# A change to a kernel

A Trainium2 kernel in Tile for eight cores. Each change is traced through the code before it is run; then its result is given, and at the end why.

## The inputs

From the reference program:

~~~python
kernel_name = 'mk_adaln_d1_jaxref_r4_f38356'
_drawn_inputs = setup_float32
def setup_float32(seed: int=0):
    np.random.seed(seed)
    _w = jnp.asarray
    def _L0_attn_setup():
        import jax, jax.numpy as jnp
        import numpy as np
        HEADS = 16
        DIM_HEAD = 64
        SCALE = DIM_HEAD ** (-0.5)
        key = jax.random.key(0)
        k1, k2, k3 = jax.random.split(key, 3)
        B, N, D = (4, 1024, 256)
        inner = HEADS * DIM_HEAD
        x = jax.random.normal(k1, (B, N, D), dtype=jnp.float32)
        w_qkv = jax.random.normal(k2, (D, 3 * inner), dtype=jnp.float32) * D ** (-0.5)
        w_out = jax.random.normal(k3, (inner, D), dtype=jnp.float32) * inner ** (-0.5)
        b_out = jnp.zeros((D,), dtype=jnp.float32)
        return {'x': x, 'w_qkv': w_qkv, 'w_out': w_out, 'b_out': b_out}
    _L0_attn_in = _L0_attn_setup()
    def _L0_ffn_setup():
        import jax, jax.numpy as jnp
        import numpy as np
        B, S, F, E, K = (4, 256, 256, 8, 2)
        H = 4 * F
        key = jax.random.key(0)
        ks = jax.random.split(key, 7)
        def xavier(k, shape):
            fan_in, fan_out = (shape[-2], shape[-1])
            scale = jnp.sqrt(6.0 / (fan_in + fan_out))
            return jax.random.uniform(k, shape, jnp.float32, -scale, scale)
        return {'x': jax.random.normal(ks[0], (B, S, F), jnp.float32), 'Wg': xavier(ks[1], (F, E)), 'bg': jnp.zeros((E,), jnp.float32), 'W1': xavier(ks[2], (E, F, H)), 'b1': jnp.zeros((E, H), jnp.float32), 'W2': xavier(ks[3], (E, H, F)), 'b2': jnp.zeros((E, F), jnp.float32)}
    _L0_ffn_in = _L0_ffn_setup()
    _L0_c = _w((lambda *s: np.random.randn(*s).astype(np.float32) * 0.05)(1, 256))
    _L0_wmod = _w((lambda *s: np.random.randn(*s).astype(np.float32) * 0.05)(256, 6 * 256) * 256 ** (-0.5))
    _d = {'L0_attn_x': _L0_attn_in['x'], 'L0_attn_w_qkv': _L0_attn_in['w_qkv'], 'L0_attn_w_out': _L0_attn_in['w_out'], 'L0_attn_b_out': _L0_attn_in['b_out'], 'L0_ffn_Wg': _L0_ffn_in['Wg'], 'L0_ffn_bg': _L0_ffn_in['bg'], 'L0_ffn_W1': _L0_ffn_in['W1'], 'L0_ffn_b1': _L0_ffn_in['b1'], 'L0_ffn_W2': _L0_ffn_in['W2'], 'L0_ffn_b2': _L0_ffn_in['b2'], 'L0_c': _L0_c, 'L0_wmod': _L0_wmod}
    _x0 = _d['L0_attn_x']
    _d['L0_attn_x'] = jax.random.normal(jax.random.fold_in(jax.random.key(0), 1), (1, 4096, 256), dtype=_x0.dtype)
    del _x0
    return _d
def setup_float32(seed=0):
    import zlib
    import numpy as np
    out = dict(_drawn_inputs(seed))
    spreads = {'L0_attn_b_out': (0.0, 0.32),
     'L0_ffn_bg': (0.0, 0.504),
     'L0_ffn_b1': (0.0, 0.512),
     'L0_ffn_b2': (0.0, 0.417)}
    factors = {}
    for name, (base, spread) in spreads.items():
        noise = np.random.default_rng([zlib.crc32(name.encode()), seed]).standard_normal(out[name].shape)
        drawn = base * np.exp(spread * noise) if base else spread * noise
        out[name] = jnp.asarray(drawn.astype(out[name].dtype))
    for name, factor in factors.items():
        out[name] = (out[name] * factor).astype(out[name].dtype)
    return out
def setup_inputs():
    return {k: jnp.asarray(v).astype(jnp.bfloat16) for k, v in setup_float32(0).items()}
~~~

## The kernel

This version passes the check below.

~~~python
import concourse.bass as bass
import concourse.mybir as mybir
BF = mybir.dt.bfloat16
F32 = mybir.dt.float32
ALU = mybir.AluOpType
ACT = mybir.ActivationFunctionType
AX = mybir.AxisListType
def input_shard_spec():
    return {"L0_attn_x": (None, ("core_a", "core_b", "hbm"), None)}
def kernel(tc, ins, outs):
    nc = tc.nc
    V, S, T, G, SY = nc.vector, nc.scalar, nc.tensor, nc.gpsimd, nc.sync
    x, wqkv, wout, bout = (ins["L0_attn_x"], ins["L0_attn_w_qkv"], ins["L0_attn_w_out"], ins["L0_attn_b_out"])
    Wg, bg, W1, b1, W2, b2 = (ins["L0_ffn_" + k] for k in ("Wg", "bg", "W1", "b1", "W2", "b2"))
    cvec, wmod = ins["L0_c"], ins["L0_wmod"]
    out = outs[0]
    NC = 8
    from contextlib import ExitStack
    es = ExitStack()
    with es:
        P1 = es.enter_context(tc.sbuf_pool(name="const", bufs=1))
        W = es.enter_context(tc.sbuf_pool(name="work", bufs=2))
        def sb(shape, dt, name):
            return P1.tile(shape, dt, name=name)
        x_sb = sb([128, 4, 256], BF, "x_sb")
        SY.dma_start(out=x_sb[:], in_=x[0].rearrange("(c p) d -> p c d", p=128))
        c_sb = sb([2, 128], BF, "c_sb")
        SY.dma_start(out=c_sb[:], in_=cvec[0].rearrange("(k p) -> k p", p=128))
        wm = sb([128, 2, 1536], BF, "wm")
        SY.dma_start(out=wm[:, :, 0:512], in_=wmod[:, 0:512].rearrange("(k p) c -> p k c", p=128))
        wqk = sb([128, 2, 2048], BF, "wqk")
        wq_r = wqkv[:, :].rearrange("(k p) c -> p k c", p=128)
        SY.dma_start(out=wqk[:, :, 0:1024], in_=wq_r[:, :, 0:1024])
        SY.dma_start(out=wqk[:, :, 1024:2048], in_=wq_r[:, :, 1024:2048])
        wv = sb([128, 2, 1024], BF, "wv")
        SY.dma_start(out=wv[:], in_=wq_r[:, :, 2048:3072])
        SY.dma_start(out=wm[:, :, 512:1536], in_=wmod[:, 512:1536].rearrange("(k p) c -> p k c", p=128))
        wo = sb([128, 8, 256], BF, "wo")
        SY.dma_start(out=wo[:], in_=wout[:, :].rearrange("(j p) c -> p j c", p=128))
        bo = sb([1, 256], BF, "bo")
        SY.dma_start(out=bo[:], in_=bout[:].rearrange("(o d) -> o d", o=1))
        wg = sb([128, 2, 8], BF, "wg")
        SY.dma_start(out=wg[:], in_=Wg[:, :].rearrange("(k p) e -> p k e", p=128))
        bgt = sb([1, 8], BF, "bgt")
        SY.dma_start(out=bgt[:], in_=bg[:].rearrange("(o d) -> o d", o=1))
        b1r = sb([64, 128], BF, "b1r")
        SY.dma_start(out=b1r[:], in_=b1[:, :].rearrange("e (c p) -> (e c) p", p=128))
        b2t = sb([8, 256], BF, "b2t")
        SY.dma_start(out=b2t[:], in_=b2[:, :])
        w1, w2 = [], []
        for e in range(8):
            a = sb([128, 2, 1024], BF, f"w1_{e}")
            SY.dma_start(out=a[:], in_=W1[e].rearrange("(k p) h -> p k h", p=128))
            b = sb([128, 8, 256], BF, f"w2_{e}")
            SY.dma_start(out=b[:], in_=W2[e].rearrange("(k p) f -> p k f", p=128))
            w1.append(a)
            w2.append(b)
        ident = sb([128, 128], BF, "ident")
        G.memset(ident[:], 0.0)
        G.affine_select(out=ident[:], in_=ident[:], compare_op=ALU.not_equal, fill=1.0, base=0,
                        pattern=[[-1, 128]], channel_multiplier=1)
        ones_r = sb([1, 128], BF, "ones_r")
        V.memset(ones_r[:], 1.0)
        mhalf = sb([128, 4], F32, "mhalf")
        G.memset(mhalf[:], -0.5)
        def rstd_of(mv, n, name):
            ve = sb([128, n], F32, name + "_ve")
            V.tensor_scalar(out=ve[:], in0=mv, scalar1=1e-5, scalar2=None, op0=ALU.add)
            r = sb([128, n], F32, name + "_r")
            G.tensor_tensor(out=r[:], in0=ve[:], in1=mhalf[:, 0:n], op=ALU.pow)
            return r
        with tc.psum_pool(name="psA", bufs=2) as PA, tc.psum_pool(name="psC", bufs=1) as PC:
            st = sb([128, 4, 6], F32, "st1")
            mv = sb([128, 4, 2], F32, "mv1")
            for c in range(4):
                V.bn_stats(out=st[:, c, :], in_=x_sb[:, c, :])
            for c in range(4):
                V.bn_aggr(out=mv[:, c, :], in_=st[:, c, :])
            r1 = rstd_of(mv[:, :, 1], 4, "ln1")
            xh = sb([128, 4, 256], BF, "xh")
            for c in range(4):
                V.tensor_scalar(out=xh[:, c, :], in0=x_sb[:, c, :], scalar1=mv[:, c, 0:1], scalar2=r1[:, c:c + 1],
                                op0=ALU.subtract, op1=ALU.mult)
            ps = PA.tile([128, 128], BF, name="pt", tag="t", padded_shape=None) if False else PA.tile([128, 1024], BF, name="pt", tag="t")
            T.transpose(ps[:, 0:2], c_sb[:], ident[0:2, 0:2])
            cT = sb([128, 2], F32, "cT")
            V.tensor_copy(out=cT[:], in_=ps[:, 0:2])
            sg = sb([128, 2], F32, "sg")
            S.activation(out=sg[:], in_=cT[:], func=ACT.Exp, scale=-1.0)
            V.tensor_scalar(out=sg[:], in0=sg[:], scalar1=1.0, scalar2=None, op0=ALU.add)
            V.reciprocal(out=sg[:], in_=sg[:])
            sc = sb([128, 2], BF, "sc")
            V.tensor_tensor(out=sc[:], in0=cT[:], in1=sg[:], op=ALU.mult)
            pm = PA.tile([128, 512], F32, name="pm", tag="t")
            for j in range(4):
                for k in range(2):
                    T.matmul(pm[:, j:j + 1], lhsT=wm[:, k, j * 128:(j + 1) * 128], rhs=sc[:, k:k + 1],
                             start=(k == 0), stop=(k == 1))
            modT = sb([128, 4], F32, "modT")
            V.tensor_scalar(out=modT[:, 0:2], in0=pm[:, 0:2], scalar1=0.0, scalar2=None, op0=ALU.add)
            V.tensor_scalar(out=modT[:, 2:4], in0=pm[:, 2:4], scalar1=1.0, scalar2=None, op0=ALU.add)
            hT = sb([128, 2, 512], BF, "hT")
            for k in range(2):
                pt = PA.tile([128, 1024], BF, name="pt", tag="t")
                for c in range(4):
                    T.transpose(pt[:, c * 128:(c + 1) * 128], xh[:, c, k * 128:(k + 1) * 128], ident[:])
                V.tensor_scalar(out=hT[:, k, :], in0=pt[:, 0:512], scalar1=modT[:, 2 + k:3 + k], scalar2=modT[:, k:k + 1],
                                op0=ALU.mult, op1=ALU.add)
            pctx = PC.tile([128, 8, 128], F32, name="pctx")
            qn, ek = [], []
            for c in range(4):
                pq = PA.tile([128, 1024], F32, name="pq", tag="mm")
                for n in range(2):
                    for k in range(2):
                        T.matmul(pq[:, n * 512:(n + 1) * 512], lhsT=hT[:, k, c * 128:(c + 1) * 128],
                                 rhs=wqk[:, k, n * 512:(n + 1) * 512], start=(k == 0), stop=(k == 1))
                eq = W.tile([128, 16, 64], F32, name="eq")
                S.activation(out=eq[:].rearrange("p h d -> p (h d)"), in_=pq[:], func=ACT.Exp, scale=0.125)
                qs = W.tile([128, 16], F32, name="qs")
                V.tensor_reduce(out=qs[:], in_=eq[:], axis=AX.X, op=ALU.add)
                V.reciprocal(out=qs[:], in_=qs[:])
                q_n = W.tile([128, 16, 64], BF, name="q_n")
                V.tensor_tensor(out=q_n[:], in0=eq[:], in1=qs[:].unsqueeze(2).to_broadcast([128, 16, 64]), op=ALU.mult)
                pk = PA.tile([128, 1024], F32, name="pk", tag="mm")
                for n in range(2):
                    for k in range(2):
                        T.matmul(pk[:, n * 512:(n + 1) * 512], lhsT=hT[:, k, c * 128:(c + 1) * 128],
                                 rhs=wqk[:, k, 1024 + n * 512:1024 + (n + 1) * 512], start=(k == 0), stop=(k == 1))
                e_k = W.tile([128, 1024], BF, name="e_k")
                S.activation(out=e_k[:], in_=pk[:], func=ACT.Exp)
                for j in range(8):
                    T.matmul(pctx[:, j, :], lhsT=e_k[:, j * 128:(j + 1) * 128],
                             rhs=q_n[:, 2 * j:2 * j + 2, :].rearrange("p h d -> p (h d)"),
                             start=(c == 0 and j % 4 == 0), stop=(c == 3), skip_group_check=True)
            pay = sb([128, 8, 64], BF, "pay")
            S.activation(out=pay[0:64], in_=pctx[0:64, :, 0:64], func=ACT.Copy)
            V.tensor_copy(out=pay[64:128], in_=pctx[64:128, :, 64:128])
            allc = sb([128, 8, 512], BF, "allc")
            with tc.collective(replica_groups=[list(range(8))], shared_outs=[allc[:]], sems=1) as cc:
                (recv,) = cc.sems
                cc.remote_dma_broadcast_einops(allc[:], pay[:].rearrange("p j d -> p (j d)"), remote_sem=recv, repeat="R p f -> S p R f")
                cc.wait_inc(recv, 16, acquire=[allc[:]])
            vT = sb([128, 8, 512], BF, "vT")
            for j in range(8):
                pv = PA.tile([128, 512], F32, name="pv", tag="t")
                for k in range(2):
                    T.matmul(pv[:], lhsT=wv[:, k, j * 128:(j + 1) * 128], rhs=hT[:, k, :], start=(k == 0), stop=(k == 1))
                if j % 2:
                    V.tensor_copy(out=vT[:, j, :], in_=pv[:])
                else:
                    S.activation(out=vT[:, j, :], in_=pv[:], func=ACT.Copy)
            scb = sb([128, 2, 128], BF, "scb")
            for k in range(2):
                V.tensor_copy(out=scb[:, k, :], in_=sc[:, k:k + 1].to_broadcast([128, 128]))
            gates = []
            for gi, c0 in enumerate((512, 1280)):
                pg = PA.tile([128, 256], F32, name="pg", tag="t")
                for k in range(2):
                    T.matmul(pg[:], lhsT=scb[:, k, :], rhs=wm[:, k, c0:c0 + 256], start=(k == 0), stop=(k == 1))
                sgn = sb([128, 256], F32, f"sgn{gi}")
                V.tensor_scalar(out=sgn[:], in0=pg[:], scalar1=0.0, scalar2=2.0, op0=ALU.is_ge, op1=ALU.mult)
                V.tensor_scalar(out=sgn[:], in0=sgn[:], scalar1=-1.0, scalar2=None, op0=ALU.add)
                mag = sb([128, 256], F32, f"mag{gi}")
                V.tensor_tensor(out=mag[:], in0=sgn[:], in1=pg[:], op=ALU.mult)
                g_ = sb([128, 256], F32, f"gate{gi}")
                V.scalar_tensor_tensor(out=g_[:], in0=mag[:], scalar=0.25, in1=sgn[:], op0=ALU.max, op1=ALU.mult)
                gates.append(g_)
            ga, gb = gates
            pm2 = PA.tile([128, 512], F32, name="pm2", tag="t")
            for jj, j in enumerate((6, 7, 8, 9)):
                for k in range(2):
                    T.matmul(pm2[:, jj:jj + 1], lhsT=wm[:, k, j * 128:(j + 1) * 128], rhs=sc[:, k:k + 1],
                             start=(k == 0), stop=(k == 1))
            modB = sb([128, 4], F32, "modB")
            V.tensor_copy(out=modB[:, 0:2], in_=pm2[:, 0:2])
            V.tensor_scalar(out=modB[:, 2:4], in0=pm2[:, 2:4], scalar1=1.0, scalar2=None, op0=ALU.add)
            wog = sb([128, 8, 256], BF, "wog")
            G.tensor_tensor(out=wog[:], in0=wo[:], in1=ga[:].unsqueeze(1).to_broadcast([128, 8, 256]), op=ALU.mult)
            bog = sb([1, 256], BF, "bog")
            V.tensor_tensor(out=bog[:], in0=bo[:], in1=ga[0:1, :], op=ALU.mult)
            wgm = sb([128, 2, 8], BF, "wgm")
            sbb = sb([128, 2, 128], BF, "sbb")
            for k in range(2):
                V.tensor_scalar(out=wgm[:, k, :], in0=wg[:, k, :], scalar1=modB[:, 2 + k:3 + k], scalar2=None, op0=ALU.mult)
                V.tensor_copy(out=sbb[:, k, :], in_=modB[:, k:k + 1].to_broadcast([128, 128]))
            pbg = PA.tile([128, 512], F32, name="pbg", tag="t")
            for k in range(2):
                T.matmul(pbg[:, 0:8], lhsT=sbb[:, k, :], rhs=wg[:, k, :], start=(k == 0), stop=False)
            T.matmul(pbg[:, 0:8], lhsT=ones_r[:], rhs=bgt[:], start=False, stop=True)
            bgb = sb([128, 8], F32, "bgb")
            V.tensor_copy(out=bgb[:], in_=pbg[:, 0:8])
            pb1 = PA.tile([128, 1024], BF, name="pb1", tag="t")
            T.transpose(pb1[:, 0:64], b1r[:], ident[0:64, 0:64])
            b1T = sb([128, 64], F32, "b1T")
            V.tensor_copy(out=b1T[:], in_=pb1[:, 0:64])
            pcs = PC.tile([128, 512], F32, name="pcs", tag="pctx")
            for r in range(8):
                T.matmul(pcs[:], lhsT=ident[:], rhs=allc[:, r, :], start=(r == 0), stop=(r == 7))
            ks = sb([128, 8], F32, "ks")
            pcs3 = pcs[:].rearrange("p (j d) -> p j d", d=64)
            V.tensor_reduce(out=ks[:], in_=pcs3, axis=AX.X, op=ALU.add)
            V.reciprocal(out=ks[:], in_=ks[:])
            cbd = sb([128, 8, 128], BF, "cbd")
            G.memset(cbd[:], 0.0)
            V.tensor_tensor(out=cbd[0:64, :, 0:64], in0=pcs3[0:64], in1=ks[0:64].unsqueeze(2).to_broadcast([64, 8, 64]), op=ALU.mult)
            V.tensor_tensor(out=cbd[64:128, :, 64:128], in0=pcs3[64:128], in1=ks[64:128].unsqueeze(2).to_broadcast([64, 8, 64]), op=ALU.mult)
            g_sb = sb([128, 8, 256], BF, "g_sb")
            for h in range(2):
                pgm = PA.tile([128, 4, 256], F32, name="pgm", tag="mm")
                for jj in range(4):
                    j = h * 4 + jj
                    T.matmul(pgm[:, jj, :], lhsT=cbd[:, j, :], rhs=wog[:, j, :], start=True, stop=True)
                if h:
                    V.tensor_copy(out=g_sb[:, 4 * h:4 * h + 4, :], in_=pgm[:])
                else:
                    S.activation(out=g_sb[:, 4 * h:4 * h + 4, :], in_=pgm[:], func=ACT.Copy)
            x1 = sb([128, 4, 256], F32, "x1")
            st2 = sb([128, 4, 6], F32, "st2")
            mv2 = sb([128, 4, 2], F32, "mv2")
            for c in range(4):
                pa = PA.tile([128, 512], F32, name="pa", tag="t")
                T.matmul(pa[:, 0:256], lhsT=ones_r[:], rhs=bog[:], start=True, stop=False)
                for j in range(8):
                    T.matmul(pa[:, 0:256], lhsT=vT[:, j, c * 128:(c + 1) * 128], rhs=g_sb[:, j, :], start=False, stop=(j == 7))
                V.tensor_tensor(out=x1[:, c, :], in0=pa[:, 0:256], in1=x_sb[:, c, :], op=ALU.add)
                V.bn_stats(out=st2[:, c, :], in_=x1[:, c, :])
                V.bn_aggr(out=mv2[:, c, :], in_=st2[:, c, :])
            r2 = rstd_of(mv2[:, :, 1], 4, "ln2")
            xh2 = sb([128, 4, 256], BF, "xh2")
            for c in range(4):
                V.tensor_scalar(out=xh2[:, c, :], in0=x1[:, c, :], scalar1=mv2[:, c, 0:1], scalar2=r2[:, c:c + 1],
                                op0=ALU.subtract, op1=ALU.mult)
            xT = sb([128, 2, 512], BF, "xT")
            hT2 = sb([128, 2, 512], BF, "hT2")
            for k in range(2):
                pt = PA.tile([128, 1024], BF, name="pt2", tag="t")
                for c in range(4):
                    T.transpose(pt[:, c * 128:(c + 1) * 128], xh2[:, c, k * 128:(k + 1) * 128], ident[:])
                S.activation(out=xT[:, k, :], in_=pt[:, 0:512], func=ACT.Copy)
                V.tensor_scalar(out=hT2[:, k, :], in0=pt[:, 0:512], scalar1=modB[:, 2 + k:3 + k], scalar2=modB[:, k:k + 1],
                                op0=ALU.mult, op1=ALU.add)
            pl = PA.tile([128, 512], F32, name="pl", tag="t")
            for c in range(4):
                for k in range(2):
                    T.matmul(pl[:, c * 8:(c + 1) * 8], lhsT=xT[:, k, c * 128:(c + 1) * 128], rhs=wgm[:, k, :],
                             start=(k == 0), stop=(k == 1))
            L = sb([128, 4, 8], F32, "L")
            V.tensor_tensor(out=L[:], in0=pl[:, 0:32].rearrange("p (c e) -> p c e", e=8),
                            in1=bgb[:].unsqueeze(1).to_broadcast([128, 4, 8]), op=ALU.add)
            m8 = sb([128, 4, 8], F32, "m8")
            i8 = sb([128, 4, 8], mybir.dt.uint32, "i8")
            for c in range(4):
                V.max(out=m8[:, c, :], in_=L[:, c, :])
            for c in range(4):
                V.max_index(out=i8[:, c, :], in_max=m8[:, c, :], in_values=L[:, c, :])
            dl = sb([128, 4, 8], F32, "dl")
            V.tensor_tensor(out=dl[:], in0=m8[:], in1=m8[:, :, 0:1].to_broadcast([128, 4, 8]), op=ALU.subtract)
            ex = sb([128, 4, 8], F32, "ex")
            S.activation(out=ex[:], in_=dl[:], func=ACT.Exp)
            ssum = sb([128, 4], F32, "ssum")
            V.tensor_reduce(out=ssum[:], in_=ex[:], axis=AX.X, op=ALU.add)
            den = sb([128, 4], F32, "den")
            V.tensor_tensor(out=den[:], in0=ex[:, :, 0], in1=ex[:, :, 1], op=ALU.add)
            V.scalar_tensor_tensor(out=den[:], in0=ssum[:], scalar=1e-8, in1=den[:], op0=ALU.mult, op1=ALU.add)
            V.reciprocal(out=den[:], in_=den[:])
            sel2 = sb([128, 4, 2], F32, "sel2")
            V.tensor_tensor(out=sel2[:], in0=ex[:, :, 0:2], in1=den[:].unsqueeze(2).to_broadcast([128, 4, 2]), op=ALU.mult)
            iof = sb([128, 4, 2], F32, "iof")
            V.tensor_copy(out=iof[:], in_=i8[:, :, 0:2])
            iota8 = sb([128, 8], F32, "iota8")
            G.iota(iota8[:], pattern=[[1, 8]], base=0, channel_multiplier=0, allow_small_or_imprecise_dtypes=True)
            oh = sb([128, 2, 4, 8], F32, "oh")
            sel = sb([128, 4, 8], F32, "sel")
            selb = sb([128, 4, 8], BF, "selb")
            tmp = sb([128, 4, 8], F32, "tmp")
            for i in range(2):
                V.tensor_tensor(out=oh[:, i], in0=iota8[:].unsqueeze(1).to_broadcast([128, 4, 8]),
                                in1=iof[:, :, i:i + 1].to_broadcast([128, 4, 8]), op=ALU.is_equal)
            V.tensor_tensor(out=sel[:], in0=oh[:, 0], in1=sel2[:, :, 0:1].to_broadcast([128, 4, 8]), op=ALU.mult)
            V.tensor_tensor(out=tmp[:], in0=oh[:, 1], in1=sel2[:, :, 1:2].to_broadcast([128, 4, 8]), op=ALU.mult)
            V.tensor_tensor(out=sel[:], in0=sel[:], in1=tmp[:], op=ALU.add)
            V.tensor_copy(out=selb[:], in_=sel[:])
            selT = sb([8, 512], BF, "selT")
            psl = PA.tile([128, 1024], BF, name="psl", tag="t")
            for c in range(4):
                T.transpose(psl[0:8, c * 128:(c + 1) * 128], selb[:, c, :], ident[:])
            V.tensor_copy(out=selT[:], in_=psl[0:8, 0:512])
        acc = sb([128, 4, 256], F32, "acc")
        y = sb([128, 4, 256], BF, "y")
        with tc.psum_pool(name="psH", bufs=4) as PH, tc.psum_pool(name="psY", bufs=1) as PY:
            pb2 = PY.tile([128, 4, 256], F32, name="pb2", tag="y")
            for c in range(4):
                T.matmul(pb2[:, c, :], lhsT=selT[:, c * 128:(c + 1) * 128], rhs=b2t[:], start=True, stop=True)
            V.tensor_copy(out=acc[:], in_=pb2[:])
            for e in range(8):
                gl = W.tile([128, 8, 512], BF, name="gl")
                for m in range(8):
                    ph = PH.tile([128, 512], F32, name="ph")
                    for k in range(2):
                        T.matmul(ph[:], lhsT=w1[e][:, k, m * 128:(m + 1) * 128], rhs=hT2[:, k, :], start=(k == 0), stop=(k == 1))
                    S.activation(out=gl[:, m, :], in_=ph[:], func=ACT.Gelu_apprx_tanh, bias=b1T[:, e * 8 + m:e * 8 + m + 1])
                py = PY.tile([128, 4, 256], F32, name="py", tag="y")
                for c in range(4):
                    for m in range(8):
                        T.matmul(py[:, c, :], lhsT=gl[:, m, c * 128:(c + 1) * 128], rhs=w2[e][:, m, :], start=(m == 0), stop=(m == 7))
                for c in range(4):
                    V.scalar_tensor_tensor(out=acc[:, c, :], in0=py[:, c, :], scalar=sel[:, c, e:e + 1], in1=acc[:, c, :],
                                           op0=ALU.mult, op1=ALU.add)
            for c in range(4):
                V.tensor_tensor(out=acc[:, c, :], in0=acc[:, c, :], in1=gb[:], op=ALU.mult)
                V.tensor_tensor(out=y[:, c, :], in0=acc[:, c, :], in1=x1[:, c, :], op=ALU.add)
            ally = sb([128, 8, 4, 256], BF, "ally")
            with tc.collective(replica_groups=[list(range(8))], shared_outs=[ally[:]], sems=1) as cc:
                (recv,) = cc.sems
                cc.remote_dma_broadcast_einops(ally[:].rearrange("p r c d -> p r (c d)"), y[:].rearrange("p c d -> p (c d)"),
                                               remote_sem=recv, repeat="R p f -> S p R f")
                cc.wait_inc(recv, 16, acquire=[ally[:]])
            SY.dma_start(out=out[0].rearrange("(r c p) d -> p (r c) d", c=4, p=128), in_=ally[:].rearrange("p r c d -> p (r c) d"))
~~~

## The check

Each version is built for the chip and then run in the instruction-level simulator with its race detector on. The run must end, and the outputs must be finite and agree with the reference within bounds. A version can fail by a data race, a semaphore race, a deadlock, NaN or inf, wrong values, a read of memory that it has not written, or a refusal by the build. The simulator fills memory that was never written with NaN and refuses most reads of bytes that still belong to an earlier tile. Tile gives a tile its slot at its first write; tiles of one tag take their slots in the order in which the code first writes them, while other ready work may be reordered; a deadlock over slots is found when the kernel is built.

## Change 1, to the kernel above

~~~diff
--- before.py
+++ after.py
@@ -19,23 +19,27 @@
     es = ExitStack()
     with es:
         P1 = es.enter_context(tc.sbuf_pool(name="const", bufs=1))
-        W = es.enter_context(tc.sbuf_pool(name="work", bufs=2))
+        es2 = ExitStack()
+        E1 = es2.enter_context(tc.sbuf_pool(name="early", bufs=1))
+        E2 = es2.enter_context(tc.sbuf_pool(name="earlyw", bufs=2))
         def sb(shape, dt, name):
             return P1.tile(shape, dt, name=name)
+        def eb(shape, dt, name):
+            return E1.tile(shape, dt, name=name)
         x_sb = sb([128, 4, 256], BF, "x_sb")
         SY.dma_start(out=x_sb[:], in_=x[0].rearrange("(c p) d -> p c d", p=128))
         c_sb = sb([2, 128], BF, "c_sb")
         SY.dma_start(out=c_sb[:], in_=cvec[0].rearrange("(k p) -> k p", p=128))
-        wm = sb([128, 2, 1536], BF, "wm")
+        wm = eb([128, 2, 1536], BF, "wm")
         SY.dma_start(out=wm[:, :, 0:512], in_=wmod[:, 0:512].rearrange("(k p) c -> p k c", p=128))
-        wqk = sb([128, 2, 2048], BF, "wqk")
+        wqk = eb([128, 2, 2048], BF, "wqk")
         wq_r = wqkv[:, :].rearrange("(k p) c -> p k c", p=128)
         SY.dma_start(out=wqk[:, :, 0:1024], in_=wq_r[:, :, 0:1024])
         SY.dma_start(out=wqk[:, :, 1024:2048], in_=wq_r[:, :, 1024:2048])
-        wv = sb([128, 2, 1024], BF, "wv")
+        wv = eb([128, 2, 1024], BF, "wv")
         SY.dma_start(out=wv[:], in_=wq_r[:, :, 2048:3072])
         SY.dma_start(out=wm[:, :, 512:1536], in_=wmod[:, 512:1536].rearrange("(k p) c -> p k c", p=128))
-        wo = sb([128, 8, 256], BF, "wo")
+        wo = eb([128, 8, 256], BF, "wo")
         SY.dma_start(out=wo[:], in_=wout[:, :].rearrange("(j p) c -> p j c", p=128))
         bo = sb([1, 256], BF, "bo")
         SY.dma_start(out=bo[:], in_=bout[:].rearrange("(o d) -> o d", o=1))
@@ -48,11 +52,13 @@
         b2t = sb([8, 256], BF, "b2t")
         SY.dma_start(out=b2t[:], in_=b2[:, :])
         w1, w2 = [], []
+        late = []
         for e in range(8):
             a = sb([128, 2, 1024], BF, f"w1_{e}")
-            SY.dma_start(out=a[:], in_=W1[e].rearrange("(k p) h -> p k h", p=128))
             b = sb([128, 8, 256], BF, f"w2_{e}")
-            SY.dma_start(out=b[:], in_=W2[e].rearrange("(k p) f -> p k f", p=128))
+            if e < 3:
+                SY.dma_start(out=a[:], in_=W1[e].rearrange("(k p) h -> p k h", p=128))
+                SY.dma_start(out=b[:], in_=W2[e].rearrange("(k p) f -> p k f", p=128))
             w1.append(a)
             w2.append(b)
         ident = sb([128, 128], BF, "ident")
@@ -61,6 +67,14 @@
                         pattern=[[-1, 128]], channel_multiplier=1)
         ones_r = sb([1, 128], BF, "ones_r")
         V.memset(ones_r[:], 1.0)
+        onesq = sb([128, 128], BF, "onesq")
+        G.memset(onesq[:], 1.0)
+        tri = sb([128, 128], BF, "tri")
+        G.affine_select(out=tri[:], in_=onesq[:], compare_op=ALU.is_gt, fill=0.0, base=0, pattern=[[1, 128]], channel_multiplier=-1)
+        ones8 = sb([128, 8], F32, "ones8")
+        G.memset(ones8[:], 1.0)
+        iotaf = sb([128, 1024], mybir.dt.float16, "iotaf")
+        G.iota(iotaf[:], pattern=[[1, 1024]], base=0, channel_multiplier=0, allow_small_or_imprecise_dtypes=True)
         mhalf = sb([128, 4], F32, "mhalf")
         G.memset(mhalf[:], -0.5)
         def rstd_of(mv, n, name):
@@ -77,7 +91,7 @@
             for c in range(4):
                 V.bn_aggr(out=mv[:, c, :], in_=st[:, c, :])
             r1 = rstd_of(mv[:, :, 1], 4, "ln1")
-            xh = sb([128, 4, 256], BF, "xh")
+            xh = eb([128, 4, 256], BF, "xh")
             for c in range(4):
                 V.tensor_scalar(out=xh[:, c, :], in0=x_sb[:, c, :], scalar1=mv[:, c, 0:1], scalar2=r1[:, c:c + 1],
                                 op0=ALU.subtract, op1=ALU.mult)
@@ -99,7 +113,7 @@
             modT = sb([128, 4], F32, "modT")
             V.tensor_scalar(out=modT[:, 0:2], in0=pm[:, 0:2], scalar1=0.0, scalar2=None, op0=ALU.add)
             V.tensor_scalar(out=modT[:, 2:4], in0=pm[:, 2:4], scalar1=1.0, scalar2=None, op0=ALU.add)
-            hT = sb([128, 2, 512], BF, "hT")
+            hT = eb([128, 2, 512], BF, "hT")
             for k in range(2):
                 pt = PA.tile([128, 1024], BF, name="pt", tag="t")
                 for c in range(4):
@@ -114,33 +128,33 @@
                     for k in range(2):
                         T.matmul(pq[:, n * 512:(n + 1) * 512], lhsT=hT[:, k, c * 128:(c + 1) * 128],
                                  rhs=wqk[:, k, n * 512:(n + 1) * 512], start=(k == 0), stop=(k == 1))
-                eq = W.tile([128, 16, 64], F32, name="eq")
+                eq = E2.tile([128, 16, 64], F32, name="eq")
                 S.activation(out=eq[:].rearrange("p h d -> p (h d)"), in_=pq[:], func=ACT.Exp, scale=0.125)
-                qs = W.tile([128, 16], F32, name="qs")
+                qs = E2.tile([128, 16], F32, name="qs")
                 V.tensor_reduce(out=qs[:], in_=eq[:], axis=AX.X, op=ALU.add)
                 V.reciprocal(out=qs[:], in_=qs[:])
-                q_n = W.tile([128, 16, 64], BF, name="q_n")
+                q_n = E2.tile([128, 16, 64], BF, name="q_n")
                 V.tensor_tensor(out=q_n[:], in0=eq[:], in1=qs[:].unsqueeze(2).to_broadcast([128, 16, 64]), op=ALU.mult)
                 pk = PA.tile([128, 1024], F32, name="pk", tag="mm")
                 for n in range(2):
                     for k in range(2):
                         T.matmul(pk[:, n * 512:(n + 1) * 512], lhsT=hT[:, k, c * 128:(c + 1) * 128],
                                  rhs=wqk[:, k, 1024 + n * 512:1024 + (n + 1) * 512], start=(k == 0), stop=(k == 1))
-                e_k = W.tile([128, 1024], BF, name="e_k")
+                e_k = E2.tile([128, 1024], BF, name="e_k")
                 S.activation(out=e_k[:], in_=pk[:], func=ACT.Exp)
                 for j in range(8):
                     T.matmul(pctx[:, j, :], lhsT=e_k[:, j * 128:(j + 1) * 128],
                              rhs=q_n[:, 2 * j:2 * j + 2, :].rearrange("p h d -> p (h d)"),
                              start=(c == 0 and j % 4 == 0), stop=(c == 3), skip_group_check=True)
-            pay = sb([128, 8, 64], BF, "pay")
+            pay = eb([128, 8, 64], BF, "pay")
             S.activation(out=pay[0:64], in_=pctx[0:64, :, 0:64], func=ACT.Copy)
             V.tensor_copy(out=pay[64:128], in_=pctx[64:128, :, 64:128])
-            allc = sb([128, 8, 512], BF, "allc")
+            allc = eb([128, 8, 512], BF, "allc")
             with tc.collective(replica_groups=[list(range(8))], shared_outs=[allc[:]], sems=1) as cc:
                 (recv,) = cc.sems
                 cc.remote_dma_broadcast_einops(allc[:], pay[:].rearrange("p j d -> p (j d)"), remote_sem=recv, repeat="R p f -> S p R f")
                 cc.wait_inc(recv, 16, acquire=[allc[:]])
-            vT = sb([128, 8, 512], BF, "vT")
+            vT = eb([128, 8, 512], BF, "vT")
             for j in range(8):
                 pv = PA.tile([128, 512], F32, name="pv", tag="t")
                 for k in range(2):
@@ -174,10 +188,12 @@
             modB = sb([128, 4], F32, "modB")
             V.tensor_copy(out=modB[:, 0:2], in_=pm2[:, 0:2])
             V.tensor_scalar(out=modB[:, 2:4], in0=pm2[:, 2:4], scalar1=1.0, scalar2=None, op0=ALU.add)
-            wog = sb([128, 8, 256], BF, "wog")
+            wog = eb([128, 8, 256], BF, "wog")
             G.tensor_tensor(out=wog[:], in0=wo[:], in1=ga[:].unsqueeze(1).to_broadcast([128, 8, 256]), op=ALU.mult)
             bog = sb([1, 256], BF, "bog")
             V.tensor_tensor(out=bog[:], in0=bo[:], in1=ga[0:1, :], op=ALU.mult)
+            b2g = sb([8, 256], BF, "b2g")
+            V.tensor_tensor(out=b2g[:], in0=b2t[:], in1=gb[0:8, :], op=ALU.mult)
             wgm = sb([128, 2, 8], BF, "wgm")
             sbb = sb([128, 2, 128], BF, "sbb")
             for k in range(2):
@@ -198,13 +214,17 @@
                 T.matmul(pcs[:], lhsT=ident[:], rhs=allc[:, r, :], start=(r == 0), stop=(r == 7))
             ks = sb([128, 8], F32, "ks")
             pcs3 = pcs[:].rearrange("p (j d) -> p j d", d=64)
-            V.tensor_reduce(out=ks[:], in_=pcs3, axis=AX.X, op=ALU.add)
+            arrived = V.tensor_reduce(out=ks[:], in_=pcs3, axis=AX.X, op=ALU.add)
+            for e in range(3, 8):
+                for d in (SY.dma_start(out=w1[e][:], in_=W1[e].rearrange("(k p) h -> p k h", p=128)),
+                          SY.dma_start(out=w2[e][:], in_=W2[e].rearrange("(k p) f -> p k f", p=128))):
+                    tc.add_manual_dep(d.ins, arrived.ins.name, mybir.DependencyInfo(mybir.DependencyClass.Sync, mybir.DependencyReason.DATA), reason="late")
             V.reciprocal(out=ks[:], in_=ks[:])
-            cbd = sb([128, 8, 128], BF, "cbd")
+            cbd = eb([128, 8, 128], BF, "cbd")
             G.memset(cbd[:], 0.0)
             V.tensor_tensor(out=cbd[0:64, :, 0:64], in0=pcs3[0:64], in1=ks[0:64].unsqueeze(2).to_broadcast([64, 8, 64]), op=ALU.mult)
             V.tensor_tensor(out=cbd[64:128, :, 64:128], in0=pcs3[64:128], in1=ks[64:128].unsqueeze(2).to_broadcast([64, 8, 64]), op=ALU.mult)
-            g_sb = sb([128, 8, 256], BF, "g_sb")
+            g_sb = eb([128, 8, 256], BF, "g_sb")
             for h in range(2):
                 pgm = PA.tile([128, 4, 256], F32, name="pgm", tag="mm")
                 for jj in range(4):
@@ -230,15 +250,12 @@
             for c in range(4):
                 V.tensor_scalar(out=xh2[:, c, :], in0=x1[:, c, :], scalar1=mv2[:, c, 0:1], scalar2=r2[:, c:c + 1],
                                 op0=ALU.subtract, op1=ALU.mult)
-            xT = sb([128, 2, 512], BF, "xT")
-            hT2 = sb([128, 2, 512], BF, "hT2")
+            xT = eb([128, 2, 512], BF, "xT")
             for k in range(2):
                 pt = PA.tile([128, 1024], BF, name="pt2", tag="t")
                 for c in range(4):
                     T.transpose(pt[:, c * 128:(c + 1) * 128], xh2[:, c, k * 128:(k + 1) * 128], ident[:])
                 S.activation(out=xT[:, k, :], in_=pt[:, 0:512], func=ACT.Copy)
-                V.tensor_scalar(out=hT2[:, k, :], in0=pt[:, 0:512], scalar1=modB[:, 2 + k:3 + k], scalar2=modB[:, k:k + 1],
-                                op0=ALU.mult, op1=ALU.add)
             pl = PA.tile([128, 512], F32, name="pl", tag="t")
             for c in range(4):
                 for k in range(2):
@@ -285,34 +302,142 @@
             for c in range(4):
                 T.transpose(psl[0:8, c * 128:(c + 1) * 128], selb[:, c, :], ident[:])
             V.tensor_copy(out=selT[:], in_=psl[0:8, 0:512])
-        acc = sb([128, 4, 256], F32, "acc")
+            mask = sb([128, 4, 8], BF, "mask")
+            V.tensor_tensor(out=mask[:], in0=oh[:, 0], in1=oh[:, 1], op=ALU.add)
+            pr = PA.tile([128, 512], F32, name="pr", tag="t")
+            prk = pr[:, 0:32].rearrange("p (c e) -> p c e", e=8)
+            T.matmul(pr[:, 0:32], lhsT=tri[:], rhs=mask[:].rearrange("p c e -> p (c e)"), start=True, stop=False, skip_group_check=True)
+            for c in range(3):
+                T.matmul(prk[:, c + 1:4, :], lhsT=onesq[:], rhs=mask[:, c:c + 1, :].to_broadcast([128, 3 - c, 8]), start=False, stop=(c == 2), skip_group_check=True)
+            pcn = PA.tile([128, 512], F32, name="pcn", tag="t")
+            for c in range(4):
+                T.matmul(pcn[:, 0:8], lhsT=onesq[:], rhs=mask[:, c, :], start=(c == 0), stop=(c == 3))
+            cnt_i = sb([128, 16], mybir.dt.int32, "cnt_i")
+            V.tensor_scalar(out=cnt_i[:, 0:8], in0=pcn[:, 0:8], scalar1=1.0, scalar2=None, op0=ALU.max)
+            cnt = sb([128, 8], F32, "cnt")
+            V.tensor_copy(out=cnt[:], in_=pcn[:, 0:8])
+            cinc = sb([128, 8], F32, "cinc")
+            V.tensor_tensor_scan(out=cinc[:], data0=ones8[:], data1=cnt[:], initial=0.0, op0=ALU.mult, op1=ALU.add)
+            offs = sb([128, 8], F32, "offs")
+            V.tensor_tensor(out=offs[:], in0=cinc[:], in1=cnt[:], op=ALU.subtract)
+            V.tensor_copy(out=cnt_i[:, 8:16], in_=offs[:])
+            posm = sb([128, 4, 8], F32, "posm")
+            V.tensor_scalar(out=posm[:], in0=mask[:], scalar1=-4096.0, scalar2=4096.0, op0=ALU.mult, op1=ALU.add)
+            V.tensor_tensor(out=posm[:], in0=posm[:], in1=prk, op=ALU.add)
+            rk = sb([128, 4, 8], F32, "rk")
+            V.tensor_tensor(out=rk[:], in0=prk, in1=offs[:].unsqueeze(1).to_broadcast([128, 4, 8]), op=ALU.add)
+            pp8 = sb([128, 2, 4, 8], F32, "pp8")
+            for i in range(2):
+                V.tensor_tensor(out=pp8[:, i], in0=oh[:, i], in1=rk[:], op=ALU.mult)
+            ppos = sb([128, 2, 4], F32, "ppos")
+            V.tensor_reduce(out=ppos[:], in_=pp8[:], axis=AX.X, op=ALU.add)
+        NS = mybir.DependencyInfo(mybir.DependencyClass.NoSync, mybir.DependencyReason.DATA)
+        ET = mybir.EngineType
+        _, nreg = nc.values_load_multi_w_load_instructions(cnt_i[0:1, 0:8], engines=[ET.PE, ET.Activation, ET.DVE], min_val=1, max_val=512,
+                                                          skip_runtime_bounds_check_because="a count of 512 tokens clamped to at least 1")
+        _, oreg = nc.values_load_multi_w_load_instructions(cnt_i[0:1, 8:16], engines=[ET.DVE], min_val=0, max_val=1024,
+                                                          skip_runtime_bounds_check_because="a prefix of counts that add up to 1024")
+        moves = {}
+        for eng in (V, T, S):
+            for e0 in (0, 4):
+                mvs = eng.move_shape([eng.shape_register(e0 + i) for i in range(4)], [[(1, nreg[e0 + i])] for i in range(4)])
+                for i in range(4):
+                    moves[eng.engine, e0 + i] = mvs
+        def dyn(eng, e, ap):
+            return ap.shape_from_register(eng.shape_register(e))
+        def after_move(eng, e, inst):
+            tc.add_manual_dep(inst.ins, moves[eng.engine, e].ins.name, NS, reason="shape register")
+        es2.close()
+        W = es.enter_context(tc.sbuf_pool(name="work", bufs=2))
+        F1 = es.enter_context(tc.sbuf_pool(name="ffn", bufs=1))
+        def sb(shape, dt, name):
+            return F1.tile(shape, dt, name=name)
+        YT = sb([128, 2, 1536], BF, "YT")
+        Pm = {}
+        GT = sb([128, 8, 512], BF, "GT")
+        Yp = sb([128, 8, 256], BF, "Yp")
         y = sb([128, 4, 256], BF, "y")
-        with tc.psum_pool(name="psH", bufs=4) as PH, tc.psum_pool(name="psY", bufs=1) as PY:
-            pb2 = PY.tile([128, 4, 256], F32, name="pb2", tag="y")
-            for c in range(4):
-                T.matmul(pb2[:, c, :], lhsT=selT[:, c * 128:(c + 1) * 128], rhs=b2t[:], start=True, stop=True)
-            V.tensor_copy(out=acc[:], in_=pb2[:])
+        with tc.psum_pool(name="psF", bufs=1) as PF:
+            X, gl = {}, {}
+            py = PF.tile([128, 2, 512], F32, name="py", tag="py", bufs=1)
+            V.memset(py[:], 0.0)
+            def build_p(e):
+                Pm[e] = W.tile([128, 4, 512], BF, name="Pm", bufs=3)
+                for c in range(4):
+                    i = V.tensor_scalar(out=dyn(V, e, Pm[e][:, c, :]), in0=dyn(V, e, iotaf[:, 0:512]), scalar1=posm[:, c, e:e + 1], scalar2=None, op0=ALU.is_equal)
+                    after_move(V, e, i)
+            def gather(e):
+                gx = PF.tile([128, 2, 512], F32, name="gx", tag="gx", bufs=1)
+                X[e] = W.tile([128, 2, 512], BF, name="X", bufs=3)
+                for k in range(2):
+                    for c in range(4):
+                        i = T.matmul(dyn(T, e, gx[:, k, :]), lhsT=xh2[:, c, k * 128:(k + 1) * 128], rhs=dyn(T, e, Pm[e][:, c, :]), start=(c == 0), stop=(c == 3))
+                        after_move(T, e, i)
+                    i = V.tensor_scalar(out=dyn(V, e, X[e][:, k, :]), in0=dyn(V, e, gx[:, k, :]), scalar1=modB[:, 2 + k:3 + k], scalar2=modB[:, k:k + 1], op0=ALU.mult, op1=ALU.add)
+                    after_move(V, e, i)
+            def layer1(e):
+                gl[e] = W.tile([128, 8, 512], BF, name="gl", bufs=2)
+                for m in range(8):
+                    ph = PF.tile([128, 512], F32, name="ph", tag="ph", bufs=3)
+                    for k in range(2):
+                        i = T.matmul(dyn(T, e, ph[:]), lhsT=w1[e][:, k, m * 128:(m + 1) * 128], rhs=dyn(T, e, X[e][:, k, :]), start=(k == 0), stop=(k == 1))
+                        after_move(T, e, i)
+                    i = S.activation(out=dyn(S, e, gl[e][:, m, :]), in_=dyn(S, e, ph[:]), func=ACT.Gelu_apprx_tanh, bias=b1T[:, e * 8 + m:e * 8 + m + 1])
+                    after_move(S, e, i)
+            def layer2(e):
+                for f in range(2):
+                    for m in range(8):
+                        i = T.matmul(dyn(T, e, py[:, f, :]), lhsT=w2[e][:, m, f * 128:(f + 1) * 128], rhs=dyn(T, e, gl[e][:, m, :]), start=(m == 0), stop=(m == 7))
+                        after_move(T, e, i)
+                V.tensor_copy(out=YT[:, :, bass.ds(oreg[e], 512)], in_=py[:])
+            Gm = {}
+            def build_g(c):
+                ga_ = W.tile([128, 1024], BF, name="ga_")
+                gb_ = W.tile([128, 1024], BF, name="gb_")
+                V.tensor_scalar(out=ga_[:], in0=iotaf[:], scalar1=ppos[:, 0, c:c + 1], scalar2=sel2[:, c, 0:1], op0=ALU.is_equal, op1=ALU.mult)
+                V.tensor_scalar(out=gb_[:], in0=iotaf[:], scalar1=ppos[:, 1, c:c + 1], scalar2=sel2[:, c, 1:2], op0=ALU.is_equal, op1=ALU.mult)
+                Gm[c] = sb([128, 1024], BF, f"Gm{c}")
+                V.tensor_tensor(out=Gm[c][:], in0=ga_[:], in1=gb_[:], op=ALU.add)
+            def trans_g(h):
+                tr = PF.tile([128, 2, 512], BF, name="tr", tag="tr", bufs=1)
+                for bb in range(2):
+                    for c in range(4):
+                        b = 2 * h + bb
+                        T.transpose(tr[:, bb, c * 128:(c + 1) * 128], Gm[c][:, b * 128:(b + 1) * 128], ident[:])
+                V.tensor_copy(out=GT[:, 2 * h:2 * h + 2, :], in_=tr[:])
+            build_p(0)
+            gather(0)
+            build_p(1)
+            gather(1)
+            layer1(0)
             for e in range(8):
-                gl = W.tile([128, 8, 512], BF, name="gl")
-                for m in range(8):
-                    ph = PH.tile([128, 512], F32, name="ph")
-                    for k in range(2):
-                        T.matmul(ph[:], lhsT=w1[e][:, k, m * 128:(m + 1) * 128], rhs=hT2[:, k, :], start=(k == 0), stop=(k == 1))
-                    S.activation(out=gl[:, m, :], in_=ph[:], func=ACT.Gelu_apprx_tanh, bias=b1T[:, e * 8 + m:e * 8 + m + 1])
-                py = PY.tile([128, 4, 256], F32, name="py", tag="y")
+                if e + 2 < 8:
+                    build_p(e + 2)
+                    gather(e + 2)
+                if e + 1 < 8:
+                    layer1(e + 1)
+                layer2(e)
+                if e < 4:
+                    build_g(e)
+                else:
+                    trans_g(e - 4)
+            for h in range(2):
+                tr = PF.tile([128, 4, 256], BF, name="tr", tag="tr", bufs=1)
+                for bb in range(4):
+                    for f in range(2):
+                        b = 4 * h + bb
+                        T.transpose(tr[:, bb, f * 128:(f + 1) * 128], YT[:, f, b * 128:(b + 1) * 128], ident[:])
+                V.tensor_tensor(out=Yp[:, 4 * h:4 * h + 4, :], in0=tr[:], in1=gb[:].unsqueeze(1).to_broadcast([128, 4, 256]), op=ALU.mult)
+            ally = sb([128, 4, 8, 256], BF, "ally")
+            out_r = out[0].rearrange("(r c p) d -> p c r d", c=4, p=128)
+            with tc.collective(replica_groups=[list(range(8))], shared_outs=[ally[:]], sems=4) as cc:
                 for c in range(4):
-                    for m in range(8):
-                        T.matmul(py[:, c, :], lhsT=gl[:, m, c * 128:(c + 1) * 128], rhs=w2[e][:, m, :], start=(m == 0), stop=(m == 7))
+                    po = PF.tile([128, 512], F32, name="po", tag="ph", bufs=3)
+                    T.matmul(po[:, 0:256], lhsT=selT[:, c * 128:(c + 1) * 128], rhs=b2g[:], start=True, stop=False)
+                    for b in range(8):
+                        T.matmul(po[:, 0:256], lhsT=GT[:, b, c * 128:(c + 1) * 128], rhs=Yp[:, b, :], start=False, stop=(b == 7))
+                    V.tensor_tensor(out=y[:, c, :], in0=po[:, 0:256], in1=x1[:, c, :], op=ALU.add)
+                    cc.remote_dma_broadcast_einops(ally[:, c], y[:, c, :], remote_sem=cc.sems[c], repeat="R p f -> S p R f")
                 for c in range(4):
-                    V.scalar_tensor_tensor(out=acc[:, c, :], in0=py[:, c, :], scalar=sel[:, c, e:e + 1], in1=acc[:, c, :],
-                                           op0=ALU.mult, op1=ALU.add)
-            for c in range(4):
-                V.tensor_tensor(out=acc[:, c, :], in0=acc[:, c, :], in1=gb[:], op=ALU.mult)
-                V.tensor_tensor(out=y[:, c, :], in0=acc[:, c, :], in1=x1[:, c, :], op=ALU.add)
-            ally = sb([128, 8, 4, 256], BF, "ally")
-            with tc.collective(replica_groups=[list(range(8))], shared_outs=[ally[:]], sems=1) as cc:
-                (recv,) = cc.sems
-                cc.remote_dma_broadcast_einops(ally[:].rearrange("p r c d -> p r (c d)"), y[:].rearrange("p c d -> p (c d)"),
-                                               remote_sem=recv, repeat="R p f -> S p R f")
-                cc.wait_inc(recv, 16, acquire=[ally[:]])
-            SY.dma_start(out=out[0].rearrange("(r c p) d -> p (r c) d", c=4, p=128), in_=ally[:].rearrange("p r c d -> p (r c) d"))
+                    cc.wait_inc(cc.sems[c], 16, acquire=[ally[:, c]])
+                    SY.dma_start(out=out_r[:, c], in_=ally[:, c])
~~~

### Trace

1. The diff in order.
- Pools: `W` moves to later; `E1` (bufs=1) and `E2` (bufs=2) open under `es2`. `wm, wqk, wv, wo, xh, hT, pay, allc, vT, wog, cbd, g_sb, xT` go to `E1`; `eq, qs, q_n, e_k` go to `E2`.
- Weight loads for e=3..7 move behind `arrived`.
- New constants: `onesq, tri, ones8, iotaf`. New `b2g`. `hT2` and `acc` go.
- Routing: `mask, pr, pcn, cnt_i, offs, posm, rk, ppos`.
- Registers: `nreg`, `oreg`, shape registers 0..7 on three engines.
- `es2.close()`, then `W`, `F1`, `psF`: `py, gx, ph, tr`, with `Pm, X, gl, YT, Gm, GT, Yp`.
- The output collective has four semaphores and `ally` is [128,4,8,256].

2. Is any `E1`/`E2` tile read after `es2.close()`? Later names are `iotaf, posm, xh2, modB, w1, w2, b1T, ppos, sel2, ident, gb, selT, b2g, x1`. All were made by the first `sb`, in `P1`. `xT`'s last reader is the `pl` matmul, earlier. Redefining `sb` affects only later calls; `rstd_of` has had both its calls by then. No released tile is read.

3. Can remote data land in reused bytes? `allc` is released after `cc.wait_inc(recv, 16, acquire=[allc[:]])` and the `pcs` matmuls, so its writes have arrived. `ally` may now lie where early tiles were. It is declared in `shared_outs=[ally[:]]`, and a collective has ready signals that its peers wait for. The local write order for those bytes comes from Tile's release of the early tiles. The printed lines show no hole there.

4. Late loads. Edge `add_manual_dep(d.ins, arrived.ins.name, Sync)` makes the load wait for the reduce of `pcs3`. That reduce needs `allc`, which needs only `pay` and peers; none needs w1[3..7]. First reader is `layer1(3)`, after the load in trace order. There is no cycle, and each weight is written before it is read.

5. Space, approximate per partition. `P1`: weights 65,536, plus about 26 KB of others. `E1`+`E2`: about 56 KB + 16.5 KB, so about 164 KB. Late: `W` is Pm 12,288 + X 6,144 + gl 16,384 + ga_/gb_ 8,192; `F1` is YT 6,144, GT 8,192, Yp 4,096, y 2,048, Gm 8,192, ally 16,384. That is about 88 KB over `P1`, near 180 KB, below the 208 KiB the Trainium skill's SBUF page gives as usable. PSUM in `psF`: py 2 + gx 2 + ph 3 + tr 1 = 8 banks, exactly eight.

6. Routing tags. `psl`, `pr`, `pcn` use tag "t" with 2 slots: `pr` takes the slot of `pl` (done at `L`), `pcn` that of `psl` (done at `selT`). `prk` is read until `rk` and nothing claims "t" after `pcn`. No slot cycle.

7. Rank. `tri` keeps 1 where j - p > 0, so `pr` counts earlier selected tokens in the same chunk. The first matmul starts over 0:32, setting the bits; c=0 adds to chunks 1..3, c=1 to 2..3, c=2 to 3. Those later ones do not start, so they add. `rhs` is a broadcast [128,3-c,8], matching `prk[:, c+1:4, :]`. The exclusive rank is right. `pcn` totals four chunks.

8. Counts. `cnt_i[:,0:8]` is max(count,1); offsets use the unclamped `cnt`. `cinc` is a running sum with `ones8`; `offs = cinc - cnt`. `posm` is rank where mask is 1, else 4096+rank, and `iotaf` in fp16 holds 0..1023 exactly. Operands are legal: `prk` is the only PSUM input of each VectorE instruction.

9. Does a partial width expose NaN? `Pm`, `gx`, `X`, `ph`, `gl` are written and read with the same register e, n columns each. `py` is the exception: `V.tensor_copy(out=YT[...512], in_=py[:])` reads all 512 columns after n were written. `V.memset(py[:], 0.0)` comes first, and by the PSUM page of the Trainium skill a starting matmul clears bits, not data. The tail is zero or an older expert's result, finite.

10. Does that tail spoil `YT`? Expert e writes offs[e]..offs[e]+511; e+1 starts at offs[e]+cnt[e] and overwrites the tail. With count 0, n=1 gives one spurious column, overwritten by the next expert at the same offset, or lying at 1024 for the last. Sum of counts is 1024, so 0..1023 are all written. Largest end is 1024+512=1536, the tile's width. All copies are on VectorE in trace order through one tile.

11. Loop by hand. Before it: gather(0), gather(1), layer1(0). e=0: gather(2), layer1(1), layer2(0), build_g(0). X[2] is the third slot. e=3: gather(5) takes X[2]'s slot, whose readers, layer1(2), were traced at e=1. gl[4] takes gl[2]'s, last read by layer2(2) at e=2. e=7: only layer2(7) and trans_g(3). `gx` has one slot, read by the `X` writes before the next gather. trans_g starts at e=4, after all four `Gm`. No first write waits on a later-written reader.

12. Shape registers. Each is set once per engine, and each user carries an edge to its move on the same engine. `moves` has keys for V, T, S and 0..7; `nreg` loads on PE, Activation, DVE match, and `oreg` on DVE serves the VectorE copy. How the register loads order before the moves is not printed; Tile's tracking is taken as it stands.

13. Combine. `Gm[c]` holds sel2 at `ppos[:, i, c]` = offs + rank, matching `YT`'s column. `GT[:, b]` is [position, token] and `Yp[:, b]` is [position, feature], multiplied by `gb`. The bias uses `b2g` = b2·gb, so y = x1 + gb·(…), as before. Transposes write unit-step, even-width bf16. Both `tr` shapes are 2 KiB.

14. Output. `ally[:, c]` is [128,8,256]; each send uses its own semaphore, waited to 16. `out_r[:, c]` addresses row r·512+c·128+p, the same mapping. Each store reads only the acquired chunk.

15. No failure was followed to an end. The riskiest new access is the full-width `py` copy into a register offset; `V.memset(py[:], 0.0)` and the ascending offsets close it. Residual doubt lies in the builder's unprinted register handling. The forecast is a pass.

Verdict before the run: it passes the check (chance of passing: 82 in 100).

### Result

The version passed the check.

## Why change 1 passed

A near version read memory that it had not written, or went out of bounds:

~~~text
concourse.bass_interp.WorkerFailure: Worker process crashed during simulation: 1 (exit code 1), 2 (exit code 1), 3 (exit code 1), 4 (exit code 1), 5 (exit code 1), 6 (exit code 1), 7 (exit code 1), 8 (exit code 1)
Worker 1 raised RuntimeError: Attempt to read data for psum tensor py_823 (id: 59) accessed memory that's potentially conflicting with
- pcs_434 (line 212, id: 27)
- pgm_467 (line 229, id: 29)
(The other workers' errors are in this exception's `raised`, and on stderr.)
~~~

From that version to this one:

~~~diff
--- before.py
+++ after.py
@@ -360,4 +360,6 @@
         with tc.psum_pool(name="psF", bufs=1) as PF:
             X, gl = {}, {}
+            py = PF.tile([128, 2, 512], F32, name="py", tag="py", bufs=1)
+            V.memset(py[:], 0.0)
             def build_p(e):
                 Pm[e] = W.tile([128, 4, 512], BF, name="Pm", bufs=3)
@@ -384,5 +386,4 @@
                     after_move(S, e, i)
             def layer2(e):
-                py = PF.tile([128, 2, 512], F32, name="py", tag="py", bufs=1)
                 for f in range(2):
                     for m in range(8):
~~~

The easiest place to break is the fixed-width read after writes of variable width. In `layer2` the matmuls write `py[:, f, :]` through `dyn`, so only the expert's n columns, while `V.tensor_copy(out=YT[:, :, bass.ds(oreg[e], 512)], in_=py[:])` reads all 512 of each half. `V.memset(py[:], 0.0)` writes both banks whole before the first expert, on one tile kept through the loop. A later tail therefore holds zeros or an older expert's columns of `py` itself. The start matmul clears bits, not data (Trainium skill, PSUM page), so the memset neither joins the sums nor is lost beyond n.

The near version made `py` inside `layer2` with no memset. Its unwritten columns still belonged to earlier tiles, and the message names `py_823` against `pcs_434` and `pgm_467`. That refusal is the checker's rule.

The copied tail does not reach the result. Expert e+1 writes from offs[e]+cnt[e] and ends no earlier than e did. The counts add up to 1024 and the last is at most 512, so only columns from 1024 up keep leftovers, within the 1536 of `YT`, and `Yp` reads 0 to 1023. What the near version would give on a chip was not run.

The trace in hindsight. The forecast was right. Step 9 decided it: it singled out `py` as the one tile read wider than written and closed it with the memset. Step 10 showed why the copied leftovers stay harmless. The near version's message confirms that the full-width read was a real risk. Step 12 rested on unprinted ordering of the register loads before the moves, and step 3 on ready signals the code does not print; the pass settles both for the simulator only.

To carry over. When a change narrows writes to a runtime width but leaves a fixed-width read of the same PSUM tile, check that one full write of that same tile comes first, and that the leftover columns are overwritten or never used.
